# A change to a kernel

A Trainium2 kernel in raw Bass. Each change is traced through the code before it is run; then its result is given, and at the end why.

## The inputs

From the reference program:

~~~python
kernel_name = 'mk_vit_tower_cls_d1_tok_img1024_r4_d450f7'
~~~

The reference program's inputs, by name, type and shape:

~~~text
x: float32 [128, 3, 224, 224]
cls_tok: float32 [1, 1, 256]
L0_tok_W: float32 [256, 768]
L0_tok_b: float32 [256]
L0_attn_W_DQ: float32 [128, 16]
L0_attn_W_UQ: float32 [16, 128]
L0_attn_W_DKV: float32 [256, 16]
L0_attn_W_UKV: float32 [32, 256]
L0_attn_W_QR: float32 [64, 16]
L0_attn_W_KR: float32 [64, 16]
L0_attn_W_O: float32 [16, 16]
L0_attn_q_norm_w: float32 [16]
L0_attn_k_norm_w: float32 [16]
L0_ffn_cn_w1: float32 [256, 256]
L0_ffn_cn_b1: float32 [256]
L0_ffn_cn_w2: float32 [256, 128]
L0_ffn_cn_b2: float32 [128]
L0_ffn_cn_w3: float32 [128, 64]
L0_ffn_cn_b3: float32 [64]
L0_ffn_cn_w4: float32 [64, 1]
L0_ffn_cn_b4: float32 [1]
L0_ffn_gc_w1: float32 [256, 128]
L0_ffn_gc_b1: float32 [128]
L0_ffn_gc_w2: float32 [128, 64]
L0_ffn_gc_b2: float32 [64]
L0_ffn_gc_w3: float32 [64, 1]
L0_ffn_gc_b3: float32 [1]
L0_ffn_adaptive_range: float32 [1]
~~~

## The kernel

This version passes the check below. Parts that the changes do not touch are left out, as marked.

~~~python
from contextlib import ExitStack
import concourse.bass as bass
from concourse import mybir
F32 = mybir.dt.float32
BF16 = mybir.dt.bfloat16
F32R = mybir.dt.float32r
ALU = mybir.AluOpType
ACT = mybir.ActivationFunctionType
AX = mybir.AxisListType
P = 128
D = 256
FT = D // P
H = 16
HD = D // H
SLOT = 32
HG = H // 4
LN_EPS = 1e-5
RMS_EPS = 1.1920929e-07
NEG = -1e30
CYCLES = 3
LN_EXP_SET = 6
Q, K, V, R = range(4)
def build(nc, a, out):
    B, _, KT, NP = a["x"].shape
    T = NP + 1
    TS = [P, T - P]
    T1 = TS[1]
    TE = T + T % 2
    E1 = TE - P
    DL = a["wdq"].shape[0]
    NR = a["wqr"].shape[0]
# ... lines 32 to 34 left out
    h1_dram = nc.dram_tensor("h1_scratch", (B, T, D), F32, kind="Internal").ap()
    mx_dram = nc.dram_tensor("mx_scratch", (2, H, T), F32, kind="Internal").ap()
    ctx = ExitStack()
    with ctx:
        def sb(name, shape, dt=F32):
            return ctx.enter_context(nc.sbuf_tensor(name, shape, dt))
        def sem(name):
            return ctx.enter_context(nc.semaphore(name))
        ps = ctx.enter_context(nc.psum_tensor("ps", [P, 8, 512], F32))
# ... lines 44 to 55 left out
        power = sb("power", [P, 2 * H])
# ... lines 57 to 85 left out
        c_base = sb("c_base", [P, 1])
        xb = sb("xb", [P, 2, KT, NP])
        hT = sb("hT", [P, 2, FT, T])
        h = sb("h", [P, 4, 2, D])
        h1 = sb("h1", [P, 2, 2, D])
        st = sb("st", [P, 2, 6])
        mv = sb("mv", [P, 2, 2])
        ve = sb("ve", [P, 2, 1])
        rstd = sb("rstd", [P, 2, 1])
        hn = sb("hn", [P, 2, D])
        hnT = sb("hnT", [P, FT, T])
        qkv = sb("qkv", [P, 4, 2, 4, H, HD + 1])
# ... lines 98 to 109 left out
        att = sb("att", [P, 2, D])
        mv2 = sb("mv2", [P, 2, 4, 2])
        with ExitStack() as first:
            def sb0(name, shape, dt=F32):
                return first.enter_context(nc.sbuf_tensor(name, shape, dt))
# ... lines 115 to 127 left out
        X = sb("X", [P, 2, 3, FT, N2])
# ... lines 129 to 140 left out
        SETS = ((0, 1, 2), (3, 4, 5))
        SBANK = (6, 7, 0, 1, 2, 3, 0, 1, 2, 3, 0, 1)
        W = (6, 7)
        KB, QB = (3, 4, 0, 5), (1, 2, 3, 4)
        HB = (4, 5)
        PB = ((4, 6), (7, 5))
        MB, CB = 0, (1, 2)
        s_w = sem("weights_loaded")
        s_blk = sem("qkv_blocks_loaded")
        s_cp = sem("pool_constants")
# ... lines 151 to 153 left out
        s_pwc = sem("weight_products_copied")
        x_loaded = [sem("x_loaded0"), sem("x_loaded1")]
        h1_stored = [sem("h1_stored0"), sem("h1_stored1")]
        tok_done = sem("tokT_done")
        hT_ready = sem("hT_ready")
        h_transposed = sem("h_transposed")
        h_ready = sem("h_ready")
        bn_done = sem("bn_done")
        mv_ready = sem("mv_ready")
        ve_done = sem("ve_done")
        rstd_done = sem("rstd_done")
# ... lines 165 to 192 left out
        s_done = sem("scores_done")
        s_max = sem("scores_max")
# ... lines 195 to 200 left out
        ctx1_ready = sem("ctx1_ready")
# ... lines 202 to 204 left out
        h1_ready = sem("h1_ready")
        pool_waits = sem("pool_waits")
        dve_waits = sem("dve_waits")
        def two(name):
            return [sem(f"{name}_c{c}") for c in range(2)]
# ... lines 210 to 218 left out
        PAIRS = B // 4
        def pairs(eng, body):
            for i in range(PAIRS):
                body(i, i > 0, i < PAIRS - 1)
        def state(cyc):
            return 2 - cyc % 2 if cyc else 0
# ... lines 225 to 247 left out
        N_CV = 21
        N_W = 16 * len(small_w)
        def images(eng, step):
            for n in range(-2, B + 3):
                step(n, n % 4)
        def there(m):
            return not isinstance(m, int) or 0 <= m < B
        def later(m, n):
            return not isinstance(m, int) or m >= n
        @block.sync
        def _(sp):
            for dst, src in small_w:
                sp.dma_start(dst, src).then_inc(s_w, 16)
            def load_x(m, par):
                sp.dma_start(xb[:, par, :, :], a["x"][m]).then_inc(x_loaded[par], 16)
            def store_h1(m, par):
                sp.wait_ge(h1_ready, m * 2 + 1)
                sp.dma_start(h1_dram[m, 0:P, :], h1[:, par, 0, :]).then_inc(h1_stored[par], 16)
                sp.wait_ge(h1_ready, m * 2 + 2)
                sp.dma_start(h1_dram[m, P:T, :], h1[0:T1, par, 1, :]).then_inc(h1_stored[par], 16)
            load_x(0, 0)
            load_x(1, 1)
            sp.wait_ge(s_cv, 1)
            sp.wait_ge(s_pwc, 5)
            for n in range(8):
                sp.dma_start(w_qkv[HD * n:HD * n + HD, :, n, :], small[:, :, :]).then_inc(s_blk, 16)
            sp.wait_ge(s_cv, N_CV)
            def pad(dst, src, pairs_, s):
                for c in range(2):
                    rows = slice(c * P // 2, c * P // 2 + P // 2)
                    sp.dma_start(dst[rows, c, pairs_, :].bitcast(F32), src[rows, pairs_, :].bitcast(F32)).then_inc(s, 16)
            def max_rows(m):
                sp.wait_ge(mxT_ready, m + 1)
                sp.dma_start(mx_dram[m % 2], mxT[:].bitcast(F32)).then_inc(mx_stored, 16)
                sp.wait_ge(mx_stored, m * 16 + 16)
                sp.wait_ge(qZ_loaded, m * 32 + 32)
                for c in range(2):
                    row = c * P // 2 + 3 * HD
                    sp.dma_start(qZ[row:row + 1, c, :, 0:T].bitcast(F32),
                                 mx_dram[m % 2:m % 2 + 1, c:H:2, :]).then_inc(mx_loaded, 16)
            def step(n, r):
                par = 1 - r % 2
                if there(n - 2):
                    max_rows(n - 2)
                if there(n - 3):
                    store_h1(n - 3, par)
                if there(n - 1):
                    for half in range(2):
                        sp.wait_ge(kT_ready, n * 4 + 2 * half - 2)
                        pad(kZ, kT[:, par], slice(4 * half, 4 * half + 4), kZ_loaded[half])
                    if there(n - 2):
                        sp.wait_ge(t_done, n * 12 - 12)
                    else:
                        sp.wait_ge(qT_ready, n * 4)
                    pad(qZ, qT, slice(0, H // 2), qZ_loaded)
                if there(n + 4) and n >= -2:
                    sp.wait_ge(tok_done, n * 2 + 6)
                    load_x(n + 4, r % 2)
            images(sp, step)
            for par in range(2):
                sp.wait_ge(h1_stored[par], 16 * B + 1)
            def load2(dst, i, c, s):
                for t in range(2):
                    src = h1_dram[:, t * P:t * P + TS[t], :].rearrange("(g n) p d -> g p n d", n=2)
                    sp.dma_start(dst[0:TS[t], c, t, :, :], src[i * 2 + c]).then_inc(s[c], 16)
            for c in range(2):
                load2(hl, 0, c, hl_loaded)
                load2(hk, 0, c, hk_loaded)
            def store_out(i, c):
                for t in range(2):
                    sp.wait_ge(y_ready[c], i * 2 + t + 1)
                    dst = out[:, t * P:t * P + TS[t], :].rearrange("(g n) p d -> g p n d", n=2)
                    sp.dma_start(dst[i * 2 + c], hk[0:TS[t], c, t, :, :]).then_inc(out_stored[c], 16)
            def next_hl(i):
                for c in range(2):
                    sp.wait_ge(hn2_ready[c], i * 4)
                    load2(hl, i, c, hl_loaded)
            def store_and_next_hk(i):
                for c in range(2):
                    store_out(i, c)
                    sp.wait_ge(out_stored[c], i * 32 + 32)
                    load2(hk, i + 1, c, hk_loaded)
            if PAIRS > 1:
# ... lines 331 to 337 left out
            for c in range(2):
                sp.wait_ge(out_stored[c], 32 * PAIRS)
        @block.gpsimd
        def _(pool):
# ... lines 342 to 345 left out
            g.memset(sign[:], 1.0).then_inc(s_cp, 1)
            g.memset(power[:], -0.5).then_inc(s_cp, 1)
            g.memset(rms_eps[:], RMS_EPS).then_inc(s_cp, 1)
            for par in range(2):
                g.memset(ve[:, par, :], 0.0).then_inc(h1_stored[par], 1)
            pool.wait_ge(s_cp, 6)
            g.affine_select(out=ident[:], in_=ident[:], compare_op=ALU.not_equal, fill=1.0, base=0,
                            pattern=[[-1, P]], channel_multiplier=1).then_inc(s_cp, 1)
# ... lines 354 to 359 left out
            def wait(semaphore, value):
                pool.wait_ge(semaphore, value).then_inc(pool_waits, 1)
            def norm(m, t):
                M = TS[t]
                n = m * 2 + t + 1
                wait(mv_ready, n)
                g.tensor_scalar(ve[:M, t, :], mv[:M, t, 1:2], LN_EPS, None, ALU.add).then_inc(ve_done, 1)
                pool.wait_ge(ve_done, n)
                g.tensor_tensor(rstd[:M, t, :], ve[:M, t, :], power[:M, 0:1], ALU.pow).then_inc(rstd_done, 1)
            def select(m, i):
                wait(e_done, m * 12 + 3 * i + 2)
                v = p0[:, i, :, 0:P]
                g.affine_select(out=v, in_=v, compare_op=ALU.is_ge, fill=0.0, base=0,
                                pattern=[[0, HG], [1, P]], channel_multiplier=-1).then_inc(m_done, 1)
                wait(e_done, m * 12 + 3 * i + 3)
                v = p1[:T1, i, :, :]
                g.affine_select(out=v, in_=v, compare_op=ALU.is_ge, fill=0.0, base=0,
                                pattern=[[0, HG], [1, T1]], channel_multiplier=-1).then_inc(m_done, 1)
            def k_weighted(m, r, t):
                M = TS[t]
                n = m * 2 + t + 1
                k = qkv[:M, r, t, K, :, 0:HD]
                wk = wk_row[:M, :].rearrange("p (o d) -> p o d", o=1).to_broadcast([M, H, HD])
                wait(qk_normed, n)
                g.tensor_tensor(k, k, wk, ALU.mult).then_inc(kw_done, 1)
                pool.wait_ge(kw_done, n)
                g.tensor_tensor(k, k, qkv[:M, r, t, R, :, 0:HD], ALU.add).then_inc(k_ready, 1)
            def k_low_part(m, r, t):
                M = TS[t]
                wait(k_high, m * 2 + t + 1)
                g.tensor_tensor(k2[:M, t, :, 2, :], qkv[:M, r, t, K, :, 0:HD], k2[:M, t, :, 0, :].bitcast(F32),
                                ALU.subtract).then_inc(k2_ready, 1)
            def q_low_part(m, r, t):
                M = TS[t]
                wait(q_high, m * 2 + t + 1)
                g.tensor_tensor(q2[:M, t, :, 1, :], qkv[:M, r, t, Q, :, 0:HD], q2[:M, t, :, 0, :].bitcast(F32),
                                ALU.subtract).then_inc(q2_ready, 1)
            def residual(m, r):
                for t in range(2):
                    M = TS[t]
                    pool.wait_ge(att_ready, m * 2 + t + 1)
                    if later(m, 2):
                        pool.wait_ge(h1_stored[r % 2], m * 16 - 16 * (r % 2) + 1)
                    g.tensor_tensor(h1[:M, r % 2, t, :], h[:M, r, t, :], att[:M, t, :], ALU.add)\
                     .then_inc(h1_ready, 1)
            def step(n, r):
                if there(n - 3):
                    residual(n - 3, (r + 1) % 4)
                if there(n + 1):
                    norm(n + 1, 0)
                    norm(n + 1, 1)
                if there(n):
                    k_weighted(n, r, 0)
                if there(n - 2):
                    for i in range(4):
                        select(n - 2, i)
                if there(n):
                    k_weighted(n, r, 1)
                    k_low_part(n, r, 0)
                    q_low_part(n, r, 0)
                    q_low_part(n, r, 1)
                    k_low_part(n, r, 1)
            pool.wait_ge(s_cv, N_CV)
            pool.wait_ge(s_w, N_W)
            images(pool, step)
            def norm2(i, c):
                wait(mv2_ready[c], i * 4 + 4)
                g.tensor_scalar(ve2[:, c, :], mv2[:, c, :, 1], LN_EPS, None, ALU.add).then_inc(ve2_done[c], 1)
                pool.wait_ge(ve2_done[c], i + 1)
                g.tensor_tensor(rstd2[:, c, :], ve2[:, c, :], power[:, 0:4], ALU.pow).then_inc(rstd2_done[c], 1)
            for i in range(PAIRS):
                for c in range(2):
                    norm2(i, c)
        @block.scalar
        def _(act):
            s = nc.scalar
            def copy(o, i_):
                return s.activation(o, i_, ACT.Copy)
            def exps(m, i):
                b0, b1, b2 = SETS[i % 2]
                for jj in range(2):
                    act.wait_ge(t_done, m * 12 + 3 * i + jj + 1)
                    s.activation(p0[:, i, 2 * jj:2 * jj + 2, :],
                                 ps[:, (b0, b1)[jj], 0:2 * TE].rearrange("p (a b) -> p a b", b=TE)[:, :, 0:T],
                                 ACT.Exp).then_inc(e_done, 1)
                act.wait_ge(t_done, m * 12 + 3 * i + 3)
                s.activation(p1[:T1, i, :, :], ps[:T1, b2, 0:4 * E1].rearrange("p (a b) -> p a b", b=E1)[:, :, 0:T1],
                             ACT.Exp).then_inc(e_done, 1)
            def hnT_copy(m, t):
                act.wait_ge(hnT_done, m * 2 + t + 1)
                a, b = t * P, t * P + TS[t]
                copy(hnT[:, :, a:b], ps[:, HB[t], 0:N2].rearrange("p (f n) -> p f n", f=FT)[:, :, a:b])\
                    .then_inc(hnT_ready, 1)
            def qkv_copy(m, r, t, g):
                M = TS[t]
                bank = ps[:M, PB[t][g], :]
                act.wait_ge(qkv_done, m * 4 + 2 * t + g + 1)
                s.activation(sq[:M, t].rearrange("p s (f g h) d -> p g (s f) (h d)", f=FT, g=2)[:, g],
                             bank[:, 0:D].rearrange("p (a e) -> p a e", a=4), ACT.Square).then_inc(sq_ready, 1)
                copy(qkv[:M, r, t, :, :, 0:HD].rearrange("p s (f g h) d -> p g (s f) h d", f=FT, g=2)[:, g],
                     bank.rearrange("p (a h d) -> p a h d", a=8, d=HD)).then_inc(qkv_ready, 1)
            def rms(m):
                act.wait_ge(ss_ready, m * 2 + 2)
                s.activation(ls[:], ss[:], ACT.Ln, bias=rms_eps[:, 0:1], scale=1.0 / HD).then_inc(ls_ready, 1)
                act.wait_ge(ls_ready, m + 1)
                s.activation(rs[:], ls[:], ACT.Exp, scale=-0.5).then_inc(rs_ready, 1)
            def q_high_part(m, r, t):
                M = TS[t]
                act.wait_ge(qk_normed, m * 2 + t + 1)
                x_ = qkv[:M, r, t, Q, :, 0:HD].rearrange("p h (o d) -> p h o d", o=1)
                copy(q2[:M, t, :, 0:3:2, :], x_.to_broadcast([M, H, 2, HD])).then_inc(q_high, 1)
            def ctx_copy(m, jj, done):
                act.wait_ge(pv_done, m * 2 + jj + 1)
                copy(ctxT[:, 2 * jj:2 * jj + 2, :], ps[:, W[jj], 0:N2].rearrange("p (a b) -> p a b", b=T))\
                    .then_inc(done, 1)
            def kT_copy(m, par, b):
                act.wait_ge(qk_transposed, m * 8 + b + 1)
                copy(kT[:, par, 2 * b:2 * b + 2, :], ps[:, KB[b], 0:2 * TE].rearrange("p (a b) -> p a b", b=TE))\
                    .then_inc(kT_ready, 1)
            def qT_copy(m, b):
                act.wait_ge(qk_transposed, m * 8 + 4 + b + 1)
                copy(qT[:, 2 * b:2 * b + 2, :], ps[:, QB[b], 0:2 * TE].rearrange("p (a b) -> p a b", b=TE))\
                    .then_inc(qT_ready, 1)
            def step(n, r):
                if there(n - 1):
                    kT_copy(n - 1, 1 - r % 2, 0)
                    kT_copy(n - 1, 1 - r % 2, 1)
                if there(n):
                    rms(n)
                if there(n - 1):
                    kT_copy(n - 1, 1 - r % 2, 2)
                    kT_copy(n - 1, 1 - r % 2, 3)
                if there(n - 1):
                    if there(n - 2):
                        act.wait_ge(qZ_loaded, n * 32 - 32)
                    qT_copy(n - 1, 0)
                    qT_copy(n - 1, 1)
                if there(n - 1):
                    qT_copy(n - 1, 2)
                    qT_copy(n - 1, 3)
                if there(n - 2):
                    for i in range(4):
                        exps(n - 2, i)
                if there(n + 1):
                    hnT_copy(n + 1, 0)
                if there(n):
                    q_high_part(n, r, 0)
                    q_high_part(n, r, 1)
                if there(n - 2):
                    ctx_copy(n - 2, 0, ctx0_ready)
                if there(n + 1):
                    hnT_copy(n + 1, 1)
                if there(n - 2):
                    ctx_copy(n - 2, 1, ctx1_ready)
                if there(n + 1):
                    for t in range(2):
                        for f in range(2):
                            qkv_copy(n + 1, (r + 1) % 4, t, f)
# ... lines 518 to 522 left out
            def x_copy(i, c):
                for f in range(FT):
                    act.wait_ge(x_done[c], i * 2 + f + 1)
                    copy(X[:, c, 0, f, :], ps[:, 4 * c + f, 0:N2]).then_inc(x_ready[c], 1)
            def gnet(i, c, l):
                act.wait_ge(g_done[c], i * 3 + l + 1)
                if l == 0:
                    s.activation(ga1[:, c, :], ps[:G1, 4 * c + 3, 0:2], ACT.Gelu, bias=gc_b1[:, 0:1],
                                 scale=1.0 / T).then_inc(g_ready[c], 1)
                elif l == 1:
                    s.activation(ga2[:, c, :], ps[:G2, 4 * c + 3, 0:2], ACT.Gelu, bias=gc_b2[:, 0:1])\
                     .then_inc(g_ready[c], 1)
                else:
                    s.activation(gth[:, c, :], ps[:, 4 * c + 3, 0:2], ACT.Tanh, bias=gc_b3[:, 1:2], scale=0.5)\
                     .then_inc(g_ready[c], 1)
# ... lines 538 to 593 left out
        def _(dve):
# ... lines 595 to 610 left out
            for b in range(2):
                v.tensor_copy(hT[:, b, :, 0], clsT[:]).then_inc(s_cv, 1)
            v.tensor_scalar(wq_row[:], wq_row[:], float(HD) ** -0.5, None, ALU.mult).then_inc(s_cv, 1)
            dve.wait_ge(s_cv, 14)
            v.tensor_tensor(wk_row[:], wk_row[:], wq_row[:], ALU.mult).then_inc(s_cv, 1)
# ... lines 616 to 624 left out
            v.tensor_scalar(c_gf[:], sign[:], ar[:, 0:1], 0.7, ALU.mult, ALU.mult).then_inc(s_cv, 1)
            v.tensor_scalar(c_base[:], sign[:], 0.1, None, ALU.mult).then_inc(s_cv, 1)
            dve.wait_ge(s_pw, 4)
            v.tensor_copy(small[:, Q, :], ps[:HD, 0, 0:HD]).then_inc(s_pwc, 1)
            v.tensor_copy(small[:, K, :], ps[:HD, 1, 0:HD]).then_inc(s_pwc, 1)
            v.tensor_copy(a_v[:], ps[:HD, 2, 0:HD]).then_inc(s_pwc, 1)
            v.tensor_tensor(small[:, R, :], ps[:HD, 3, 0:HD], wq_row[:HD, :], ALU.mult).then_inc(s_pwc, 1)
            dve.wait_ge(s_pw, 5)
            v.tensor_copy(small[:, V, :], ps[:HD, 4, 0:HD]).then_inc(s_pwc, 1)
            def embed(m, par, t):
                M = TS[t]
                dve.wait_ge(h_transposed, m * 2 + 2)
                if later(m, 4):
                    dve.wait_ge(h1_ready, m * 2 + t - 7)
                v.tensor_copy(h[:M, par, t, :], ps[:M, W[1], t * D:t * D + D]).then_inc(h_ready, 1)
            def embed_copy(m, buf, ft):
                dve.wait_ge(tok_done, m * 2 + ft + 1)
                if m >= 2:
                    dve.wait_ge(h_transposed, m * 2 - 2)
                v.tensor_scalar(hT[:, buf, ft, 1:T], ps[:, W[ft], 0:NP], tok_bT[:, ft:ft + 1], None,
                                ALU.add).then_inc(hT_ready, 1)
            def stats(m, par, t):
                M = TS[t]
                n = m * 2 + t + 1
                dve.wait_ge(h_ready, n)
                v.bn_stats(st[:M, t, :], h[:M, par, t, :]).then_inc(bn_done, 1)
                dve.wait_ge(bn_done, n).then_inc(dve_waits, 1)
                v.bn_aggr(mv[:M, t, :], st[:M, t, :]).then_inc(mv_ready, 1)
            def hn_apply(m, par, t):
                M = TS[t]
                dve.wait_ge(rstd_done, m * 2 + t + 1)
                v.tensor_scalar(hn[:M, t, :], h[:M, par, t, :], mv[:M, t, 0:1], rstd[:M, t, :],
                                ALU.subtract, ALU.mult).then_inc(hn_ready, 1)
            def mxT_copy(m):
                dve.wait_ge(mx_transposed, m + 1)
                if m:
                    dve.wait_ge(mx_stored, m * 16)
                v.tensor_copy(mxT[:], ps[:H, MB, 0:T]).then_inc(mxT_ready, 1)
            def rms_sum(m, t):
                M = TS[t]
                dve.wait_ge(sq_ready, m * 4 + 2 * t + 2)
                v.tensor_reduce(ss[:M, t, :], sq[:M, t].rearrange("p s h d -> p (s h) d"), AX.X, ALU.add)\
                 .then_inc(ss_ready, 1)
            def rms_small(m):
                dve.wait_ge(ss_ready, m * 2 + 2)
                v.tensor_scalar(xh[:], ss[:], -0.5 / HD, -0.5 * RMS_EPS, ALU.mult, ALU.add).then_inc(xh_ready, 1)
                dve.wait_ge(rs_ready, m + 1)
                v.tensor_tensor(y2[:], rs[:], rs[:], ALU.mult).then_inc(y2_ready, 1)
                dve.wait_ge(xh_ready, m + 1)
                dve.wait_ge(y2_ready, m + 1)
                v.tensor_tensor(y2[:], y2[:], xh[:], ALU.mult).then_inc(y2x_ready, 1)
                dve.wait_ge(y2x_ready, m + 1)
                v.scalar_tensor_tensor(rms[:], y2[:], 1.5, rs[:], ALU.add, ALU.mult).then_inc(rms_ready, 1)
            def rms_mul(m, r_, t):
                M = TS[t]
                dve.wait_ge(rms_ready, m + 1)
                qk = qkv[:M, r_, t, Q:K + 1, :, 0:HD]
                r = rms[:M, t, :].rearrange("p (s h o) -> p s h o", s=2, o=1).to_broadcast([M, 2, H, HD])
                v.tensor_tensor(qk, qk, r, ALU.mult).then_inc(qk_normed, 1)
            def k_sum(m, r, t):
                M = TS[t]
                n = m * 2 + t + 1
                k = qkv[:M, r, t, K, :, 0:HD]
                dve.wait_ge(k_ready, n)
                if t == 0 and there(m - 1):
                    dve.wait_ge(qk_transposed, m * 8 - 4)
                k4 = k.rearrange("p h (o d) -> p h o d", o=1).to_broadcast([M, H, 2, HD])
                v.tensor_copy(k2[:M, t, :, 0:2, :], k4).then_inc(k_high, 1)
            def attend(m):
                for t in range(2):
                    M = TS[t]
                    c = ps[:M, CB[t], :].rearrange("p (h d) -> p h d", d=SLOT)
                    dve.wait_ge(ctx_transposed, m * 2 + t + 1)
                    v.reciprocal(rden[:M, t, :], c[:, :, HD]).then_inc(rden_done, 1)
                    dve.wait_ge(rden_done, m * 2 + t + 1)
                    if later(m, 1):
                        dve.wait_ge(h1_ready, m * 2 + t - 1)
                    r = rden[:M, t, :].rearrange("p (h o) -> p h o", o=1).to_broadcast([M, H, HD])
                    v.tensor_tensor(att[:M, t, :].rearrange("p (h d) -> p h d", d=HD), c[:, :, 0:HD], r,
                                    ALU.mult).then_inc(att_ready, 1)
            def maxima(m, i):
                n = m * 12 + 3 * i
                b0, b1, b2 = SBANK[3 * i:3 * i + 3]
                dve.wait_ge(s_done, n + 1)
                v.tensor_reduce(mx[:, 0, 4 * i:4 * i + 4], ps[:, b0, :].rearrange("p (a b) -> p a b", b=P),
                                AX.X, ALU.max, negate=True).then_inc(s_max, 1)
                for jj, b in enumerate((b1, b2)):
                    dve.wait_ge(s_done, n + 2 + jj)
                    v.tensor_reduce(mx[:T1, 1, 4 * i + 2 * jj:4 * i + 2 * jj + 2],
                                    ps[:T1, b, 0:2 * TE].rearrange("p (a b) -> p a b", b=TE),
                                    AX.X, ALU.max, negate=True).then_inc(s_max, 1)
            def step(n, r):
                xr = (r + 1) % 4
                if there(n):
                    rms_sum(n, 0)
                    rms_sum(n, 1)
                if there(n - 3):
                    attend(n - 3)
                if there(n + 1):
                    embed(n + 1, xr, 0)
                    embed(n + 1, xr, 1)
                if there(n):
                    rms_small(n)
                if there(n + 1):
                    stats(n + 1, xr, 0)
                    stats(n + 1, xr, 1)
                if there(n):
                    rms_mul(n, r, 0)
                    rms_mul(n, r, 1)
                if there(n + 1):
                    hn_apply(n + 1, xr, 0)
                if there(n + 2):
                    embed_copy(n + 2, r % 2, 0)
                if there(n + 1):
                    hn_apply(n + 1, xr, 1)
                if there(n + 2):
                    embed_copy(n + 2, r % 2, 1)
                if there(n - 1):
                    maxima(n - 1, 0)
                if there(n - 1):
                    maxima(n - 1, 1)
                if there(n):
                    k_sum(n, r, 0)
                if there(n - 1):
                    maxima(n - 1, 2)
                if there(n):
                    k_sum(n, r, 1)
                if there(n - 1):
                    maxima(n - 1, 3)
                    mxT_copy(n - 1)
            images(dve, step)
            def stats2(i, c):
                dve.wait_ge(hl_loaded[c], i * 32 + 32)
                for k in range(4):
                    t, n = divmod(k, 2)
                    v.bn_stats(st2[:TS[t], c, k, :], hl[:TS[t], c, t, n, :]).then_inc(bn2_done[c], 1)
                dve.wait_ge(bn2_done[c], i * 4 + 4).then_inc(dve_waits, 1)
                for k in range(4):
                    M = TS[k // 2]
                    v.bn_aggr(mv2[:M, c, k, :], st2[:M, c, k, :]).then_inc(mv2_ready[c], 1)
            def apply2(i, c, first):
                dve.wait_ge(rstd2_done[c], i + 1)
                if not first:
                    dve.wait_ge(x_done[c], i * 2)
                for k in range(4):
                    t, n = divmod(k, 2)
                    M = TS[t]
                    v.tensor_scalar(hn2[:M, c, k, :], hl[:M, c, t, n, :], mv2[:M, c, k, 0:1],
                                    rstd2[:M, c, k:k + 1], ALU.subtract, ALU.mult).then_inc(hn2_ready[c], 1)
            def gsums(i, c):
                dve.wait_ge(x_ready[c], i * 2 + 2)
                v.tensor_reduce(gsum[:, c, :, :], X[:, c, 0, :, :].rearrange("p f (n t) -> p (f n) t", t=T), AX.X,
                                ALU.add).then_inc(gsum_ready[c], 1)
            def alphas(i, c):
                dve.wait_ge(g_ready[c], i * 3 + 3)
                v.tensor_scalar(alpha[:, c, :], gth[:, c, :], c_gf[:, 0:1], c_base[:, 0:1], ALU.mult, ALU.add)\
                 .then_inc(alpha_ready[c], 1)
            def update(i, c, cyc, first):
# ... lines 783 to 797 left out
                dve.wait_ge(u0_ready[c], n)
                v.tensor_tensor(new[:, 0, :], base[:, c, 0, :], u0[:, c, :], ALU.add).then_inc(x0_new[c], 1)
                v.scalar_tensor_tensor(u1[:, c, :], old[:, 0, :], c_tf[:, 0:1], th[:, c, :], ALU.mult, ALU.mult)\
                 .then_inc(u1_ready[c], 1)
# ... lines 802 to 804 left out
            def finish(i, c):
                dve.wait_ge(hk_loaded[c], i * 32 + 32)
                for t in range(2):
                    M = TS[t]
                    dve.wait_ge(y_done[c], i * 2 + t + 1)
                    y = hk[:M, c, t, :, :]
                    v.tensor_tensor(y, y, ps[:M, 4 * c + 2 + t, :].rearrange("p (n d) -> p n d", n=2), ALU.add)\
                     .then_inc(y_ready[c], 1)
# ... lines 813 to 848 left out
        def _(pe):
# ... lines 850 to 863 left out
            pe.wait_ge(s_cp, 10)
            def tok(m, par, ft, ks):
                for k in ks:
                    mm = t_.matmul(ps[:, W[ft], 0:NP], w_tok[:, k, ft * P:ft * P + P], xb[:, par, k, :],
                                   start=k == 0, stop=k == KT - 1)
                if KT - 1 in ks:
                    mm.then_inc(tok_done, 1)
            def h_transpose(m, buf):
                pe.wait_ge(hT_ready, m * 2 + 2)
                for t in range(2):
                    M = TS[t]
                    for ft in range(FT):
                        mm = t_.transpose(ps[:M, W[1], t * D + ft * P:t * D + ft * P + P],
                                          hT[:, buf, ft, t * P:t * P + M], ident[:, :])
                    mm.then_inc(h_transposed, 1)
            def mx_transpose(m):
                for t in range(2):
                    M = TS[t]
                    mm = t_.transpose(ps[:H, MB, t * P:t * P + M], mx[:M, t, :], ident[:M, :M])
                mm.then_inc(mx_transposed, 1)
            def hn_transpose(m, t):
                M = TS[t]
                pe.wait_ge(hn_ready, m * 2 + t + 1)
                for f in range(FT):
                    mm = t_.transpose(ps[:, HB[t], f * T + t * P:f * T + t * P + M],
                                      hn[:M, t, f * P:f * P + P], ident[:M, :M])
                mm.then_inc(hnT_done, 1)
            def project(m, t):
                M = TS[t]
                for f in range(FT):
                    for g in range(2):
                        rows = slice(g * P // 2, g * P // 2 + P // 2)
                        bank = ps[:M, PB[t][g], :].rearrange("p (s f e) -> p f s e", s=4, f=FT)
                        mm = t_.matmul(bank[:, f], hnT[rows, f, t * P:t * P + M],
                                       w_qkv[rows, :, 4 * g:4 * g + 4, :].rearrange("p s h d -> p s (h d)"),
                                       start=True, stop=True)
                        if f == FT - 1:
                            mm.then_inc(qkv_done, 1)
            def scoresT(m, par, i):
                n = m * 12 + 3 * i
                b0, b1, b2 = SETS[i % 2]
                def products(b, x_, j, keys, queries, last):
                    M, N = keys.stop - keys.start, queries.stop - queries.start
                    mm = t_.matmul(ps[:M, b, x_ * 2 * N:x_ * 2 * N + 2 * N].rearrange("p (a b) -> p a b", b=N),
                                   kT[:, par, j, keys], qZ[:, :, j, queries], start=x_ == 0, stop=last)
                    if last:
                        mm.then_inc(t_done, 1)
# ... lines 911 to 935 left out
            def qk_transpose(x2, banks, b):
                for j2 in range(2):
                    h = 2 * (2 * b + j2)
                    for t in range(2):
                        M = (P, E1)[t]
                        mm = t_.transpose(ps[:, banks[b], j2 * TE + t * P:j2 * TE + t * P + M].bitcast(F32R),
                                          x2[:M, t, h:h + 2, :, :].rearrange("p h s d -> p (h s d)"),
                                          ident_r[:M, :M])
                mm.then_inc(qk_transposed, 1)
            def ctx_transpose(m, t):
                M = TS[t]
                for j in range(4):
                    mm = t_.transpose(ps[:M, CB[t], j * P:j * P + P], ctxT[:, j, t * P:t * P + M], ident[:, :])
                mm.then_inc(ctx_transposed, 1)
            def scores(m, i):
                for u in range(3):
                    use = 3 * i + u
                    b = SBANK[use]
                    if use < 2 and there(m + 3):
                        pe.wait_ge(hT_ready, m * 2 + 7 + use)
                    elif use == 1 and there(m + 2):
                        pe.wait_ge(h_ready, m * 2 + 6)
                    elif 2 <= use < 6 and there(m - 1):
                        pe.wait_ge(e_done, m * 12 + use - 7)
                    elif use >= 6:
                        pe.wait_ge(s_max, m * 12 + use - 3)
                    if u == 0:
                        for x_ in range(2):
# ... lines 964 to 972 left out
                        t_.matmul(bank[:, :, P:TE], ident_b[:T1, :T1], mask1[:T1], start=False, stop=True)\
                          .then_inc(s_done, 1)
            def step(n, r):
                m, o, x, y = n - 1, n - 2, n + 1, n + 2
                ypar = r % 2
                def embed_part(ft, part):
                    if there(y):
                        if part == 0 and ft == 0:
                            pe.wait_ge(x_loaded[ypar], y * 8 + 16 - 8 * ypar)
                            if there(n):
                                pe.wait_ge(qkv_ready, n * 4 + 2)
                        elif part == 0 and there(x):
                            pe.wait_ge(h_ready, x * 2 + 2)
                        tok(y, ypar, ft, (2 * part, 2 * part + 1))
                if there(x):
                    if there(n):
                        pe.wait_ge(qkv_ready, n * 4 + 3)
                    h_transpose(x, 1 - r % 2)
                if there(m):
                    pe.wait_ge(k2_ready, n * 2)
                    qk_transpose(k2, KB, 0)
# ... lines 994 to 1044 left out
                if there(o):
                    if there(m):
                        pe.wait_ge(s_max, n * 12 - 11)
                    pv(o, (r + 2) % 4, 0)
                if there(x):
                    hn_transpose(x, 1)
                if there(o):
                    if there(m):
                        pe.wait_ge(s_max, n * 12 - 10)
                    pv(o, (r + 2) % 4, 1)
                if there(m):
                    pe.wait_ge(kZ_loaded[1], n * 32)
                    scores(m, 2)
                if there(x):
                    if isinstance(n, int) and n == -1:
                        pe.wait_ge(s_blk, 128)
                    if there(y) and not there(m):
                        pe.wait_ge(hT_ready, y * 2 + 2)
                    pe.wait_ge(hnT_ready, x * 2 + 1)
                    if there(o):
                        pe.wait_ge(ctx0_ready, n - 1)
# ... lines 1066 to 1070 left out
                    if there(o):
                        pe.wait_ge(ctx1_ready, n - 1)
                    project(x, 1)
                if there(m):
                    pe.wait_ge(s_max, n * 12)
                    mx_transpose(m)
                if there(o):
                    pe.wait_ge(ctx0_ready, n - 1)
                    pe.wait_ge(ctx1_ready, n - 1)
                    ctx_transpose(o, 0)
                    ctx_transpose(o, 1)
            images(pe, step)
            def x_transpose(i, c):
                pe.wait_ge(hn2_ready[c], i * 4 + 4)
                for f in range(FT):
                    for k in range(4):
                        t, n = divmod(k, 2)
                        M = TS[t]
                        mm = t_.transpose(ps[:, 4 * c + f, n * T + t * P:n * T + t * P + M],
                                          hn2[:M, c, k, f * P:f * P + P], ident[:M, :M])
                    mm.then_inc(x_done[c], 1)
            def gnet(i, c, l):
                b = 4 * c + 3
                if l == 0:
                    pe.wait_ge(gsum_ready[c], i + 1)
                    for f in range(FT):
                        mm = t_.matmul(ps[:G1, b, 0:2], gc_w1[:, f, :], gsum[:, c, f, :], start=f == 0,
                                       stop=f == FT - 1)
                else:
                    pe.wait_ge(g_ready[c], i * 3 + l)
                    mm = t_.matmul(ps[:G2, b, 0:2], gc_w2[:], ga1[:, c, :], start=True, stop=True) if l == 1 else \
                        t_.matmul(ps[:, b, 0:2], gc_w3r[:], ga2[:, c, :], start=True, stop=True)
                mm.then_inc(g_done[c], 1)
            def layer(i, c, cyc, l, prev=True, nxt=True):
# ... lines 1105 to 1126 left out
                elif l == 2:
                    pe.wait_ge(l_ready[c], n + 3)
                    pe.wait_ge(g_ready[c], i * 3 + 6 if last and nxt and c else i * 3 + 4 if last and nxt else i * 3 + 3)
                    t_.matmul(ps[:F3, 4 * c + 3, 0:N2], cn_w3[:], a2[:, c, :], start=True, stop=True)\
                      .then_inc(l_done[c], 1)
# ... lines 1132 to 1135 left out
            def y_transpose(i, c, nxt):
                pe.wait_ge(x0_new[c], i * CYCLES + CYCLES)
                pe.wait_ge(x1_new[c], i * CYCLES + CYCLES)
                if nxt:
                    pe.wait_ge(g_ready[c], i * 3 + 6)
                for t in range(2):
                    M = TS[t]
                    for n in range(2):
                        for f in range(FT):
                            mm = t_.transpose(ps[:M, 4 * c + 2 + t, n * D + f * P:n * D + f * P + P],
                                              X[:, c, state(CYCLES), f, n * T + t * P:n * T + t * P + M], ident[:, :])
                    mm.then_inc(y_done[c], 1)
# ... lines 1148 to 1188 left out
def kernel(**inputs):
# ... lines 1190 to 1192 left out
    def lay(name, prefix="L0_"):
        return np.asarray(inputs[prefix + name])
    x = np.asarray(inputs["x"])
    B, C, Hh, Ww = x.shape
    S = 16
    gh, gw = Hh // S, Ww // S
    KT = C * S * S // P
# ... lines 1200 to 1218 left out
    for n, arr in arrays.items():
        arr = np.ascontiguousarray(arr)
        feeds[f"in_{n}"] = arr
        aps[n] = nc.dram_tensor(f"in_{n}", arr.shape, mybir.dt.from_np(arr.dtype), kind="ExternalInput").ap()
    shape = (B, gh * gw + 1, D)
    out = nc.dram_tensor("out", shape, F32, kind="ExternalOutput").ap()
# ... lines 1225 to 1228 left out
~~~

## The check

Each version is built for the chip and then run in the instruction-level simulator with its race detector on. The run must end, and the outputs must be finite and agree with the reference within bounds. A version can fail by a data race, a semaphore race, a deadlock, NaN or inf, wrong values, a read of memory that it has not written, or a refusal by the build. The simulator fills memory that was never written with NaN and refuses most reads of bytes that still belong to an earlier tile.

## Change 1, to the kernel above

~~~diff
--- before.py
+++ after.py
@@ -86,12 +86,12 @@
         c_base = sb("c_base", [P, 1])
         xb = sb("xb", [P, 2, KT, NP])
         hT = sb("hT", [P, 2, FT, T])
-        h = sb("h", [P, 4, 2, D])
+        h = sb("h", [P, 6, 2, D])
         h1 = sb("h1", [P, 2, 2, D])
         st = sb("st", [P, 2, 6])
-        mv = sb("mv", [P, 2, 2])
-        ve = sb("ve", [P, 2, 1])
-        rstd = sb("rstd", [P, 2, 1])
+        mv = sb("mv", [P, 2, 2, 2])
+        ve = sb("ve", [P, 2, 2, 1])
+        rstd = sb("rstd", [P, 2, 2, 1])
         hn = sb("hn", [P, 2, D])
         hnT = sb("hnT", [P, FT, T])
         qkv = sb("qkv", [P, 4, 2, 4, H, HD + 1])
@@ -144,7 +144,7 @@
         KB, QB = (3, 4, 0, 5), (1, 2, 3, 4)
         HB = (4, 5)
         PB = ((4, 6), (7, 5))
-        MB, CB = 0, (1, 2)
+        MB, CB = 0, (2, 1)
         s_w = sem("weights_loaded")
         s_blk = sem("qkv_blocks_loaded")
         s_cp = sem("pool_constants")
@@ -248,7 +248,7 @@
         N_CV = 21
         N_W = 16 * len(small_w)
         def images(eng, step):
-            for n in range(-2, B + 3):
+            for n in range(-3, B + 3):
                 step(n, n % 4)
         def there(m):
             return not isinstance(m, int) or 0 <= m < B
@@ -300,9 +300,9 @@
                     else:
                         sp.wait_ge(qT_ready, n * 4)
                     pad(qZ, qT, slice(0, H // 2), qZ_loaded)
-                if there(n + 4) and n >= -2:
-                    sp.wait_ge(tok_done, n * 2 + 6)
-                    load_x(n + 4, r % 2)
+                if there(n + 5):
+                    sp.wait_ge(tok_done, n * 2 + 8)
+                    load_x(n + 5, 1 - r % 2)
             images(sp, step)
             for par in range(2):
                 sp.wait_ge(h1_stored[par], 16 * B + 1)
@@ -347,7 +347,7 @@
             g.memset(power[:], -0.5).then_inc(s_cp, 1)
             g.memset(rms_eps[:], RMS_EPS).then_inc(s_cp, 1)
             for par in range(2):
-                g.memset(ve[:, par, :], 0.0).then_inc(h1_stored[par], 1)
+                g.memset(ve[:, par, :, :], 0.0).then_inc(h1_stored[par], 1)
             pool.wait_ge(s_cp, 6)
             g.affine_select(out=ident[:], in_=ident[:], compare_op=ALU.not_equal, fill=1.0, base=0,
                             pattern=[[-1, P]], channel_multiplier=1).then_inc(s_cp, 1)
@@ -363,9 +363,10 @@
                 M = TS[t]
                 n = m * 2 + t + 1
                 wait(mv_ready, n)
-                g.tensor_scalar(ve[:M, t, :], mv[:M, t, 1:2], LN_EPS, None, ALU.add).then_inc(ve_done, 1)
+                b = m % 2
+                g.tensor_scalar(ve[:M, b, t, :], mv[:M, b, t, 1:2], LN_EPS, None, ALU.add).then_inc(ve_done, 1)
                 pool.wait_ge(ve_done, n)
-                g.tensor_tensor(rstd[:M, t, :], ve[:M, t, :], power[:M, 0:1], ALU.pow).then_inc(rstd_done, 1)
+                g.tensor_tensor(rstd[:M, b, t, :], ve[:M, b, t, :], power[:M, 0:1], ALU.pow).then_inc(rstd_done, 1)
             def select(m, i):
                 wait(e_done, m * 12 + 3 * i + 2)
                 v = p0[:, i, :, 0:P]
@@ -400,25 +401,25 @@
                     pool.wait_ge(att_ready, m * 2 + t + 1)
                     if later(m, 2):
                         pool.wait_ge(h1_stored[r % 2], m * 16 - 16 * (r % 2) + 1)
-                    g.tensor_tensor(h1[:M, r % 2, t, :], h[:M, r, t, :], att[:M, t, :], ALU.add)\
+                    g.tensor_tensor(h1[:M, r % 2, t, :], h[:M, m % 6, t, :], att[:M, t, :], ALU.add)\
                      .then_inc(h1_ready, 1)
             def step(n, r):
                 if there(n - 3):
                     residual(n - 3, (r + 1) % 4)
-                if there(n + 1):
-                    norm(n + 1, 0)
-                    norm(n + 1, 1)
                 if there(n):
                     k_weighted(n, r, 0)
+                    k_weighted(n, r, 1)
                 if there(n - 2):
                     for i in range(4):
                         select(n - 2, i)
                 if there(n):
-                    k_weighted(n, r, 1)
                     k_low_part(n, r, 0)
                     q_low_part(n, r, 0)
                     q_low_part(n, r, 1)
                     k_low_part(n, r, 1)
+                if there(n + 2):
+                    norm(n + 2, 0)
+                    norm(n + 2, 1)
             pool.wait_ge(s_cv, N_CV)
             pool.wait_ge(s_w, N_W)
             images(pool, step)
@@ -631,29 +632,30 @@
             v.tensor_tensor(small[:, R, :], ps[:HD, 3, 0:HD], wq_row[:HD, :], ALU.mult).then_inc(s_pwc, 1)
             dve.wait_ge(s_pw, 5)
             v.tensor_copy(small[:, V, :], ps[:HD, 4, 0:HD]).then_inc(s_pwc, 1)
-            def embed(m, par, t):
+            def embed(m, t):
                 M = TS[t]
                 dve.wait_ge(h_transposed, m * 2 + 2)
-                if later(m, 4):
-                    dve.wait_ge(h1_ready, m * 2 + t - 7)
-                v.tensor_copy(h[:M, par, t, :], ps[:M, W[1], t * D:t * D + D]).then_inc(h_ready, 1)
+                if later(m, 6):
+                    dve.wait_ge(h1_ready, m * 2 + t - 11)
+                v.tensor_copy(h[:M, m % 6, t, :], ps[:M, W[1], t * D:t * D + D]).then_inc(h_ready, 1)
             def embed_copy(m, buf, ft):
                 dve.wait_ge(tok_done, m * 2 + ft + 1)
                 if m >= 2:
                     dve.wait_ge(h_transposed, m * 2 - 2)
                 v.tensor_scalar(hT[:, buf, ft, 1:T], ps[:, W[ft], 0:NP], tok_bT[:, ft:ft + 1], None,
                                 ALU.add).then_inc(hT_ready, 1)
-            def stats(m, par, t):
+            def stats(m, t):
                 M = TS[t]
                 n = m * 2 + t + 1
                 dve.wait_ge(h_ready, n)
-                v.bn_stats(st[:M, t, :], h[:M, par, t, :]).then_inc(bn_done, 1)
+                v.bn_stats(st[:M, t, :], h[:M, m % 6, t, :]).then_inc(bn_done, 1)
                 dve.wait_ge(bn_done, n).then_inc(dve_waits, 1)
-                v.bn_aggr(mv[:M, t, :], st[:M, t, :]).then_inc(mv_ready, 1)
-            def hn_apply(m, par, t):
-                M = TS[t]
+                v.bn_aggr(mv[:M, m % 2, t, :], st[:M, t, :]).then_inc(mv_ready, 1)
+            def hn_apply(m, t):
+                M = TS[t]
+                b = m % 2
                 dve.wait_ge(rstd_done, m * 2 + t + 1)
-                v.tensor_scalar(hn[:M, t, :], h[:M, par, t, :], mv[:M, t, 0:1], rstd[:M, t, :],
+                v.tensor_scalar(hn[:M, t, :], h[:M, m % 6, t, :], mv[:M, b, t, 0:1], rstd[:M, b, t, :],
                                 ALU.subtract, ALU.mult).then_inc(hn_ready, 1)
             def mxT_copy(m):
                 dve.wait_ge(mx_transposed, m + 1)
@@ -714,44 +716,45 @@
                                     ps[:T1, b, 0:2 * TE].rearrange("p (a b) -> p a b", b=TE),
                                     AX.X, ALU.max, negate=True).then_inc(s_max, 1)
             def step(n, r):
-                xr = (r + 1) % 4
                 if there(n):
                     rms_sum(n, 0)
+                if there(n - 2):
+                    mxT_copy(n - 2)
+                if there(n):
                     rms_sum(n, 1)
                 if there(n - 3):
                     attend(n - 3)
-                if there(n + 1):
-                    embed(n + 1, xr, 0)
-                    embed(n + 1, xr, 1)
                 if there(n):
                     rms_small(n)
-                if there(n + 1):
-                    stats(n + 1, xr, 0)
-                    stats(n + 1, xr, 1)
+                if there(n + 2):
+                    embed(n + 2, 0)
+                    embed(n + 2, 1)
                 if there(n):
                     rms_mul(n, r, 0)
                     rms_mul(n, r, 1)
+                if there(n + 2):
+                    stats(n + 2, 0)
+                    stats(n + 2, 1)
                 if there(n + 1):
-                    hn_apply(n + 1, xr, 0)
-                if there(n + 2):
-                    embed_copy(n + 2, r % 2, 0)
+                    hn_apply(n + 1, 0)
+                if there(n + 3):
+                    embed_copy(n + 3, 1 - r % 2, 0)
                 if there(n + 1):
-                    hn_apply(n + 1, xr, 1)
-                if there(n + 2):
-                    embed_copy(n + 2, r % 2, 1)
+                    hn_apply(n + 1, 1)
+                if there(n + 3):
+                    embed_copy(n + 3, 1 - r % 2, 1)
                 if there(n - 1):
                     maxima(n - 1, 0)
+                if there(n):
+                    k_sum(n, r, 0)
                 if there(n - 1):
                     maxima(n - 1, 1)
                 if there(n):
-                    k_sum(n, r, 0)
+                    k_sum(n, r, 1)
                 if there(n - 1):
                     maxima(n - 1, 2)
-                if there(n):
-                    k_sum(n, r, 1)
                 if there(n - 1):
                     maxima(n - 1, 3)
-                    mxT_copy(n - 1)
             images(dve, step)
             def stats2(i, c):
                 dve.wait_ge(hl_loaded[c], i * 32 + 32)
@@ -951,10 +954,10 @@
                 for u in range(3):
                     use = 3 * i + u
                     b = SBANK[use]
-                    if use < 2 and there(m + 3):
-                        pe.wait_ge(hT_ready, m * 2 + 7 + use)
-                    elif use == 1 and there(m + 2):
-                        pe.wait_ge(h_ready, m * 2 + 6)
+                    if use < 2 and there(m + 4):
+                        pe.wait_ge(hT_ready, m * 2 + 9 + use)
+                    elif use == 1 and there(m + 3):
+                        pe.wait_ge(h_ready, m * 2 + 8)
                     elif 2 <= use < 6 and there(m - 1):
                         pe.wait_ge(e_done, m * 12 + use - 7)
                     elif use >= 6:
@@ -973,21 +976,21 @@
                         t_.matmul(bank[:, :, P:TE], ident_b[:T1, :T1], mask1[:T1], start=False, stop=True)\
                           .then_inc(s_done, 1)
             def step(n, r):
-                m, o, x, y = n - 1, n - 2, n + 1, n + 2
-                ypar = r % 2
+                m, o, x, y, z = n - 1, n - 2, n + 1, n + 2, n + 3
+                zpar = 1 - r % 2
                 def embed_part(ft, part):
-                    if there(y):
+                    if there(z):
                         if part == 0 and ft == 0:
-                            pe.wait_ge(x_loaded[ypar], y * 8 + 16 - 8 * ypar)
+                            pe.wait_ge(x_loaded[zpar], z * 8 + 16 - 8 * zpar)
                             if there(n):
                                 pe.wait_ge(qkv_ready, n * 4 + 2)
-                        elif part == 0 and there(x):
-                            pe.wait_ge(h_ready, x * 2 + 2)
-                        tok(y, ypar, ft, (2 * part, 2 * part + 1))
-                if there(x):
+                        elif part == 0 and there(y):
+                            pe.wait_ge(h_ready, y * 2 + 2)
+                        tok(z, zpar, ft, (2 * part, 2 * part + 1))
+                if there(y):
                     if there(n):
                         pe.wait_ge(qkv_ready, n * 4 + 3)
-                    h_transpose(x, 1 - r % 2)
+                    h_transpose(y, r % 2)
                 if there(m):
                     pe.wait_ge(k2_ready, n * 2)
                     qk_transpose(k2, KB, 0)
@@ -1058,8 +1061,8 @@
                 if there(x):
                     if isinstance(n, int) and n == -1:
                         pe.wait_ge(s_blk, 128)
-                    if there(y) and not there(m):
-                        pe.wait_ge(hT_ready, y * 2 + 2)
+                    if there(z) and not there(m):
+                        pe.wait_ge(hT_ready, z * 2 + 2)
                     pe.wait_ge(hnT_ready, x * 2 + 1)
                     if there(o):
                         pe.wait_ge(ctx0_ready, n - 1)
@@ -1071,14 +1074,18 @@
                     if there(o):
                         pe.wait_ge(ctx1_ready, n - 1)
                     project(x, 1)
-                if there(m):
-                    pe.wait_ge(s_max, n * 12)
-                    mx_transpose(m)
                 if there(o):
                     pe.wait_ge(ctx0_ready, n - 1)
                     pe.wait_ge(ctx1_ready, n - 1)
+                    if there(m):
+                        pe.wait_ge(s_max, n * 12 - 3)
                     ctx_transpose(o, 0)
+                if there(m):
+                    pe.wait_ge(s_max, n * 12)
+                if there(o):
                     ctx_transpose(o, 1)
+                if there(m):
+                    mx_transpose(m)
             images(pe, step)
             def x_transpose(i, c):
                 pe.wait_ge(hn2_ready[c], i * 4 + 4)
~~~

### Trace

1. The hunks, in order.
   - `h` goes from 4 to 6 slots; `mv`, `ve`, `rstd` gain a parity dimension.
   - `CB` goes from `(1, 2)` to `(2, 1)`.
   - `images` starts at -3.
   - `load_x` runs for n+5.
   - The `ve` memset is reshaped.
   - `norm` uses `b = m % 2`. `residual` reads `h[m % 6]`. In Pool's step both `k_weighted` calls lead and `norm(n + 2)` ends.
   - `embed`, `stats`, `hn_apply` are reindexed.
   - In the DVE step, `mxT_copy(n - 2)` moves to the front, `embed`/`stats` go to n+2, `embed_copy` to n+3, and `k_sum` is earlier.
   - PE: `scores` waits shift by one image, `tok` works on z=n+3, `h_transpose` on y=n+2, `ctx_transpose` precedes `mx_transpose`.

2. Space and shapes. `h` grows from 8192 to 12288 bytes per partition; the statistics add a few dozen. The total cannot be formed from the printed lines. `ve[:M, b, t, :]` and `rstd[:M, b, t, :]` are [M, 1], legal as pointer scalars and Pool operands in SBUF. Nothing moves Pool onto PSUM.

3. Are the x loads still matched? At n=-3, r=1, so image 2 goes to parity 0 after `tok_done` 2, which is image 0 finished. PE waits `z * 8 + 16 - 8 * zpar`: z=0 par 0 gives 16, z=1 par 1 gives 16, z=2 par 0 gives 32. At a middle n, image n+3 was issued in SP step n-2. At the end, n+5=B-1 is the last load. Counts agree with two-parity semaphores, and one load per parity is outstanding.

4. Are hT buffers consistent? `embed_copy(n + 3, 1 - r % 2)` gives image 0 buffer 0 at n=-3. `h_transpose(y, r % 2)` gives image 0 buffer 0 at n=-2. Image 2 overwrites buffer 0 at n=-1 after `h_transposed` 2, image 0's transposes. That wait closes it.

5. Bank 7 at the start. n=-3: tok(0). n=-2: `h_transpose(0)` waits `hT_ready` 2, so the copy out has finished; tok(1, ft 1) waits `h_ready` 2. n=-1: `h_transpose(1)` waits 4, tok(2) waits `h_ready` 4, and `project(0, 1)` waits `hT_ready` 6 through `there(z) and not there(m)`. n=0 waits 8. From n=1, `scores` use 0 and 1 wait `m * 2 + 9 + use` = 2(n+3)+1+use, exactly z's two copies.

6. Banks 6 and 7 at the end. At n=B-3 z is absent and y=B-1 exists, so use 1 waits `h_ready` m*2+8 = 2B. At n=B-2 neither branch fires, though `project(n)` of the step before wrote both banks. Could `qkv_copy` still be reading? ACT issues `qkv_copy(n)` before `kT_copy(n - 1)`, whose increments gate SP's kZ padding. The wait on `kZ_loaded[1]` is printed for `scores(m, 2)`; the one for half 0 is in unprinted lines. The old code stood in this position at n=B-1 too, so the chain through ACT order has to exist there.

7. Six slots of h. `embed(m)` runs in DVE step m-2 and waits `h1_ready` m*2+t-11 = 2(m-6)+t+1, the residual that read the same slot and t. That residual leads Pool step m-3. For m=6, t=0 the wait is 1. Closed without a cycle.

8. Parity of mv and rstd. `stats(n + 2)` overwrites the slot of image n. `hn_apply(n)` ran in DVE step n-1 and had waited `rstd_done` for n, so Pool's `norm(n)` had read `mv`. Pool's write of `rstd` for n+2 waits `mv_ready`, raised after `hn_apply(n)` on the in-order Vector queue; the Trainium skill's VectorE page has a next op start only after the previous pipe drains. `hn_apply(n + 1)` in step n consumes `norm(n + 1)` from Pool step n-1; image 0 is normalised in step -2 and applied in -1.

9. mxT moved one step. `mx_transpose(m)` ends PE step n. `mxT_copy` runs in DVE step n+1 before any `maxima`, so `mx` is not overwritten early. SP's `max_rows(n - 2)` waits `mxT_ready` n-1, met in DVE step n after `rms_sum(n, 0)`, which needs only ACT step n-1. `mx_stored` (n-2)*16 comes from SP step n-1. The last copy, image B-1, falls at n=B+1, inside the range. Bank 0 is next written by the k transposes, `KB[2]`; their guard is in lines left out. The old copy was also late on DVE, after `k_sum(n, 1)`, so nothing but a wait on it could guard that write, and such a wait does not form a cycle now.

10. CB swapped. `ctx_transpose(o, 0)` writes bank 2, whose last score use is 8; `s_max` n*12-3 = m*12+9 covers it. `ctx_transpose(o, 1)` writes bank 1, last use 11, covered by `s_max` n*12. `mx_transpose` into bank 0, use 10, is covered by the same wait. With m absent at n=B+1, the ctx waits follow all `exps` on ACT. `attend` reads `CB[t]`, so reader and writer agree. The next writers are `QB[0]`=1 and `QB[1]`=2 in unprinted lines. A per-t wait there would now be one short; a wait on both, or the `h_ready` wait (embed follows `attend` on DVE), would not.

11. Deadlock. DVE's `embed(n + 2)` now follows `rms_small(n)`, which needs ACT `rms(n)`, which follows `kT_copy(n - 1)` blocks 0 and 1, hence PE's KB 0 and 1. PE waits `h_ready` only at `embed_part(1, 0)`. KB 0 is printed ahead of it; the place of KB 1 is left out. `k_sum(n, 0)` before `maxima(n - 1, 1)` needs `k_weighted(n, 0)`, and `k_sum(n, 1)` before `maxima(n - 1, 2)` needs `k_weighted(n, 1)`. Both now precede `select` on Pool, and need only `rms_mul(n)`, earlier on DVE. `norm(n + 2)` at Pool's end is consumed one step later. No printed cycle remains.

12. Weighing. Every printed index and count shifts by one image consistently, including both ends. The riskiest new access is `ctx_transpose` into swapped banks, closed on the write side by `s_max` n*12-3 and n*12; its next overwriter is unprinted. A conflict there would be the first fault if any, with a cycle or space second. The forecast is that the check is met.

Verdict before the run: it passes the check (chance of passing: 76 in 100).

### Result

The version passed the check. It also gave the right result on a Trainium2 chip.

## Why change 1 passed

A near version failed with a data race:

~~~text
PsumBankConflict: PSUM bank conflict (core 0): PE WRITE(ps) and the earlier DVE READ(ps) both use PSUM bank 2, partitions 0-31, and nothing orders them: the earlier instruction is DVE instruction #133 and engine PE is only synchronized with DVE instructions through #132.
Prior Instruction I-21233 : DVE TensorReduce wait:S[scores_done]>=21 out=[dt.float32@mx_set+26:[[32, 69], [1, 2]]] in=[dt.float32@ps_set+1024:[[4096, 69], [198, 2], [1, 198]]] op=AluOpType.max axis=AxisListType.X negate=True  update:S[scores_max]++1
[cut]
~~~

From that version to this one:

~~~diff
--- before.py
+++ after.py
@@ -1078,4 +1078,6 @@
                     pe.wait_ge(ctx0_ready, n - 1)
                     pe.wait_ge(ctx1_ready, n - 1)
+                    if there(m):
+                        pe.wait_ge(s_max, n * 12 - 3)
                     ctx_transpose(o, 0)
                 if there(m):
~~~

The easiest place to break is `CB = 0, (2, 1)` in the changed `MB, CB` line: `ctx_transpose(o, 0)` now writes bank 2, which `scores(m, 2)` uses last, and it now stands ahead of the wait on `s_max` n*12 that it used to follow. `SBANK[8]` is 2, and the DVE read of use 8 is the increment of `s_max` to m*12+9.

The line that closes it is `pe.wait_ge(s_max, n * 12 - 3)`. With m = n-1 this is exactly m*12+9.

The near version lacks only that line and its `if there(m):`. In its message the DVE TensorReduce waits `scores_done` >= 21 and reads from element 1024, which is bank 2. Its output `mx_set+26` is row 1, column 10, so i=2, jj=1, use 8, and 21 = 12+9 gives m=1. PE is ordered only through DVE #132, likely use 7: `scores` use 11 waits `s_max` m*12+8 = 20. The missing 21 is n*12-3 at n=2. The PE write is likely `ctx_transpose(0, 0)`; the message names its bank, not the call.

The deciding rule is stated by the message and by the PSUM page: two engines on one bank and quadrant must be ordered. The wait on `s_max` n*12 covers `ctx_transpose(o, 1)` in bank 1 and `mx_transpose` in bank 0.

The trace in hindsight. The forecast was right. Step 10 decided it: bank 2, use 8 and m*12+9 all recount.

Step 11 is false in "PE waits `h_ready` only at `embed_part(1, 0)`": `scores` also has `pe.wait_ge(h_ready, m * 2 + 8)`, as step 6 says. At n=B-3 it needs `embed(B-1)`, in that same DVE step. Its "need only `rms_mul(n)`" also leaves out `residual(n - 3)`, which stands ahead of both `k_weighted` calls on Pool, and `k_sum(n, 0)` waits `qk_transposed` as well.

Step 8 overstates "a next op start only after the previous pipe drains": the VectorE page adds that a next op that is not held starts earlier.

Step 1 is loose: `residual(n - 3)` leads Pool's step, ahead of `k_weighted`, and `mxT_copy(n - 2)` follows `rms_sum(n, 0)`, as steps 7 and 9 say. Step 9 overstates "nothing but a wait on it could guard that write": a wait on any later DVE increment, such as `h_ready`, would order it too. Step 12 overstates "Every printed index and count shifts by one image": the `h1_ready` wait in `embed` moves by two images, from `m * 2 + t - 7` to `m * 2 + t - 11`, because `h` gains two slots.

Steps 6, 9, 10 and 11 rest partly on left-out lines: the kZ half 0 wait, the guard on bank 0, the `QB` guards and the place of KB 1. The result settles these doubts, and the space doubt of step 2, for the case that was run.

To carry over. When a change swaps the PSUM banks of two writers or moves a writer earlier, recompute for each bank the last read or write by each other engine and check that what the writer waits for covers it, by that access's own increment or a later compute increment of that engine, directly or through other engines, and not only by the one before it.
